# A change to a kernel

A Trainium2 kernel in Tile for eight cores. Each change is traced through the code before it is run; then its result is given, and at the end why.

## The inputs

From the reference program:

~~~python
kernel_name = 'mk_seq_preln_d1_jaxref_r4_e393f2'
~~~

The reference program's inputs, by name, type and shape, before any split over the cores:

~~~text
L0_attn_x: bfloat16 [32, 512, 256]
L0_attn_W_dq: bfloat16 [64, 256]
L0_attn_W_uq: bfloat16 [256, 64]
L0_attn_W_dkv: bfloat16 [64, 256]
L0_attn_W_uk: bfloat16 [256, 64]
L0_attn_W_uv: bfloat16 [256, 64]
L0_attn_W_o: bfloat16 [256, 256]
L0_ffn_weight: bfloat16 [256, 256]
L0_ffn_aux_weight1: bfloat16 [256, 256]
L0_ffn_aux_weight2: bfloat16 [256, 256]
L0_ffn_bias: bfloat16 [256]
~~~

## The kernel

This version passes the check below.

~~~python
from collections import defaultdict
from contextlib import ExitStack
from concourse import mybir
from concourse.kernels.custom_comms.operand import get_peer_info
from concourse.libnrt import PhysicalAddress, logical_to_physical_core_id
dt = mybir.dt
ALU = mybir.AluOpType
AF = mybir.ActivationFunctionType
AX = mybir.AxisListType
F16, F32, BF16 = dt.float16, dt.float32, dt.bfloat16
NB, T, C, NH, HD, KVL = 4, 512, 256, 16, 16, 64
NEG = -60000.0
EPS = 1e-5
def input_shard_spec():
    return {"L0_attn_x": (("core_a", "core_b", "hbm"), None, None)}
LAG = 10
NG = 6
NQ = 4 * NB
def kernel(tc, ins, outs):
    with ExitStack() as es:
        body(tc, ins, outs, es)
def to_rank0(arm):
    base = arm.logical - arm.logical % 8
    return get_peer_info(arm.pa, PhysicalAddress.from_phys(logical_to_physical_core_id(base, arm.node_id_4),
                                                           node_id=arm.node_id_4))
def body(tc, ins, outs, es):
    nc = tc.nc
    out = outs[0]
    x = ins["L0_attn_x"]
    ET = mybir.EngineType
    cst = es.enter_context(tc.sbuf_pool(name="cst", bufs=1))
    per = es.enter_context(tc.sbuf_pool(name="per", bufs=1))
    wk = es.enter_context(tc.sbuf_pool(name="wk", bufs=2))
    ptp = es.enter_context(tc.sbuf_pool(name="pt", bufs=5))
    psc = es.enter_context(tc.psum_pool(name="psc", bufs=2))
    pst = es.enter_context(tc.psum_pool(name="pst", bufs=4))
    es.enter_context(tc.manual_schedule(engines={ET.PE, ET.Activation, ET.DVE, ET.Pool, ET.SP}))
    def pm(shape, dtype, name):
        return pst.tile(shape, dtype, name=name, tag="b")
    xs = per.tile([128, NB, 4, C], BF16, name="xs")
    def load_x(b, js=range(4), eng=nc.sync):
        eng.dma_start(out=xs[:, b, js[0]:js[-1] + 1],
                      in_=x[b].rearrange("(j p) c -> p j c", p=128)[:, js[0]:js[-1] + 1])
    def load2(name, key, eng=nc.sync, copies=1):
        ap = ins[key].rearrange("(k p) m -> p k m", p=128)
        m = ap.shape[2]
        t = cst.tile([128, 2, copies * m], BF16, name=name)
        for i in range(copies):
            eng.dma_start(out=t[:, :, i * m:(i + 1) * m], in_=ap)
        return t
    load_x(0, range(0, 2))
    wuq = load2("wuq", "L0_attn_W_uq", nc.scalar)
    load_x(0, range(2, 4))
    wc = cst.tile([128, C], BF16, name="wc")
    nc.scalar.dma_start(out=wc[0:64], in_=ins["L0_attn_W_dq"][:, :])
    wuk = load2("wuk", "L0_attn_W_uk", nc.sync, 2)
    nc.scalar.dma_start(out=wc[64:128], in_=ins["L0_attn_W_dkv"][:, :])
    warm = cst.tile([128, 1], F32, name="warm")
    nc.vector.memset(warm[:], 0.0)
    nc.scalar.activation(out=warm[:], in_=warm[:], func=AF.Exp)
    onesb = cst.tile([128, 128], BF16, name="onesb")
    nc.vector.memset(onesb[:], 1.0)
    onesf = cst.tile([128, 512], F16, name="onesf")
    nc.vector.memset(onesf[:, 0:128], 1.0)
    nc.vector.memset(onesf[0:32, 128:512], 1.0)
    zer = cst.tile([32, 32], F16, name="zer")
    nc.vector.memset(zer[:], 0.0)
    mhalf = cst.tile([128, 4], F32, name="mhalf")
    nc.vector.memset(mhalf[:], -0.5)
    bsel = cst.tile([128, 128], BF16, name="bsel")
    nc.vector.memset(bsel[:], 0.0)
    nc.vector.memset(bsel[0:1, :], 1.0)
    biast = cst.tile([128, C], BF16, name="biast")
    nc.vector.memset(biast[:], 0.0)
    biasb = cst.tile([128, C], BF16, name="biasb")
    cmean = cst.tile([128, 128], F16, name="cmean")
    nc.vector.memset(cmean[:], 1.0 / C)
    def select(out, in_, pattern, base, cm, op, fill):
        nc.gpsimd.affine_select(out=out, in_=in_, pattern=pattern, base=base, channel_multiplier=cm,
                                compare_op=op, fill=fill)
    identb = cst.tile([128, 128], BF16, name="identb")
    select(identb[:], onesb[:], [[1, 128]], 0, -1, ALU.is_equal, 0.0)
    ident = cst.tile([128, 128], F16, name="ident")
    select(ident[:], onesf[:, 0:128], [[1, 128]], 0, -1, ALU.is_equal, 0.0)
    codes = cst.tile([128, 2, 544], F16, name="codes")
    sel = codes[:, 0, 0:512].rearrange("p (i t) -> p i t", i=4)
    tri = codes[:, 0, 512:544]
    selT = codes[:, 1, 0:512].rearrange("p (i t) -> p i t", i=4)
    triT = codes[:, 1, 512:544]
    BIG = 1024
    def fine_codes():
        one = onesf[0:32].rearrange("p (i t) -> p i t", i=4)
        select(sel[0:32], one, [[-32, 4], [1, 128]], 1, -1, ALU.is_equal, 0.0)
        select(sel[0:32], sel[0:32], [[-32, 4], [1, 128]], 1, BIG, ALU.is_ge, 1.0)
        select(tri[0:32], zer[:], [[-1, 32]], -1, 1, ALU.is_ge, NEG)
    def fine_codes_t():
        one = onesf[0:32].rearrange("p (i t) -> p i t", i=4)
        select(selT[0:32], one, [[-32, 4], [1, 128]], -1, -1, ALU.is_equal, 0.0)
        select(selT[0:32], selT[0:32], [[32, 4], [-1, 128]], 32 + 31 * BIG, -BIG, ALU.is_ge, 1.0)
        select(triT[0:32], zer[:], [[1, 32]], -1, -1, ALU.is_ge, NEG)
    def spread_codes(h):
        for r in range(1, 4):
            nc.sync.dma_start(out=codes[32 * r:32 * r + 32, h], in_=codes[0:32, h])
    fine_codes()
    spread_codes(0)
    onesk = cst.tile([128, 1], F32, name="onesk")
    nc.vector.tensor_reduce(out=onesk[:], in_=ident[:, 16:128:32], axis=AX.X, op=ALU.add)
    qPs = [per.tile([128, 4, T], F16, name=f"qP{u}") for u in range(2)]
    kPs = [per.tile([128, 4, T], F16, name=f"kP{u}") for u in range(2)]
    wcT = cst.tile([128, 2, 128], F16, name="wcT")
    WU = cst.tile([128, C], F16, name="WU")
    WP = cst.tile([128, 128], F16, name="WP")
    nc.vector.memset(WP[:].bitcast(F32), 0.0)
    G = cst.tile([64, 128], F16, name="G")
    veff = cst.tile([128, C], F16, name="veff")
    WF = cst.tile([128, 2, C], F16, name="WF")
    def pad_heads(ps):
        nc.vector.tensor_copy(out=WP[ps].rearrange("p (r d) -> p r d", d=32)[:, :, 0:16],
                              in_=WU[ps, 0:64].rearrange("p (r d) -> p r d", d=16))
    def transp2(src, dst):
        p = pm([128, 2, 2, 128], BF16, "tp")
        for a in range(2):
            for k in range(2):
                nc.tensor.transpose(p[:, a, k], src[:, k, a * 128:(a + 1) * 128], identb[:])
        nc.scalar.copy(out=dst[:], in_=p[:].rearrange("p a k m -> p a (k m)"))
    def contract(lhs, rhs, n=C):
        p = pm([lhs.shape[2], n], F32, "wp")
        for k in range(2):
            nc.tensor.matmul(p[:], lhsT=lhs[:, k], rhs=rhs[:, k], start=(k == 0), stop=(k == 1))
        return p
    def full(lhs, rhs):
        p = pm([128, 2, C], F32, "wp")
        for m in range(2):
            for k in range(2):
                nc.tensor.matmul(p[:, m], lhsT=lhs[:, k, m * 128:(m + 1) * 128], rhs=rhs[:, k],
                                 start=(k == 0), stop=(k == 1))
        return p
    def ln_stats(src, j, mv, nm):
        st = wk.tile([128, 6], F32, name="st" + nm)
        nc.vector.bn_stats(out=st[:], in_=src[:, j])
        nc.vector.bn_aggr(out=mv[:, j], in_=st[:])
    def ln_rstd(mv, nm, js=slice(0, 4), rs=None):
        if rs is None:
            rs = wk.tile([128, 4], F32, name="rs" + nm)
        nc.vector.tensor_scalar(out=rs[:, js], in0=mv[:, js, 1], scalar1=EPS, scalar2=None, op0=ALU.add)
        nc.gpsimd.tensor_tensor(out=rs[:, js], in0=rs[:, js], in1=mhalf[:, js], op=ALU.pow)
        return rs
    def ln_apply(eng, xn, src, j, mv, rs):
        eng.tensor_scalar(out=xn[:, j], in0=src[:, j], scalar1=mv[:, j, 0:1],
                          scalar2=rs[:, j:j + 1], op0=ALU.subtract, op1=ALU.mult)
    def ln_transpose(xn, xnT, copy, js=range(4)):
        n = len(js) * 128
        pT = pm([128, 2, n], F16, "xT")
        for i, j in enumerate(js):
            for k in range(2):
                nc.tensor.transpose(pT[:, k, i * 128:(i + 1) * 128], xn[:, j, k * 128:(k + 1) * 128], ident[:])
        copy(out=xnT[:, :, js[0] * 128:js[0] * 128 + n], in_=pT[:])
    state = {}
    def a_alloc(b):
        state[b] = dict(
            qP=qPs[b % 2], kP=kPs[b % 2],
            mv=wk.tile([128, 4, 2], F32, name="mv1"),
            xn=wk.tile([128, 4, C], F16, name="xn1"),
            xnT=wk.tile([128, 2, T], F16, name="xnT1"),
            u=wk.tile([128, 2, 2, T], F16, name="u"),
            cT=wk.tile([128, T], F16, name="cT"),
            V=wk.tile([128, 4, NH, 17], F16, name="V", bufs=3),
            x2=wk.tile([128, 4, C], F16, name="x2", bufs=3),
        )
        nc.gpsimd.memset(state[b]["V"][:, :, :, 16:17], 1.0)
        return state[b]
    def a_latent(b, copy, ts=slice(0, T)):
        s = state[b]
        n = ts.stop - ts.start
        p = pm([128, n], F32, "pj")
        for k in range(2):
            nc.tensor.matmul(p[:], lhsT=wcT[:, k], rhs=s["xnT"][:, k, ts], start=(k == 0), stop=(k == 1))
        copy(out=s["cT"][:, ts], in_=p[:])
    def a_first(b):
        s = state[b]
        ps = [pm([128, T], F32, "pj") for _ in range(2)]
        for i, p in enumerate(ps):
            rows = slice(64 * i, 64 * i + 64)
            nc.tensor.matmul(p[:], lhsT=WP[rows], rhs=s["cT"][rows], start=True, stop=True,
                             tile_position=(64 * i, 0))
        nc.vector.tensor_copy(out=s["qP"][:, 0], in_=ps[0][:])
        nc.scalar.activation(out=s["kP"][:, 0], in_=ps[1][:], func=AF.Identity, bias=onesk[:])
    def a_heads(b, a):
        s = state[b]
        ps = [pm([128, T], F32, "pj") for _ in range(2)]
        for i, p in enumerate(ps):
            rows = slice(64 * i, 64 * i + 64)
            nc.tensor.matmul(p[:], lhsT=WU[rows, a * 128:(a + 1) * 128], rhs=s["cT"][rows], start=True, stop=True,
                             tile_position=(64 * i, 0))
        for i, p in enumerate(ps):
            nc.scalar.copy(out=s["u"][:, i, a], in_=p[:])
    def a_place(b, i, q, slots=slice(0, 2), eng=nc.sync):
        s = state[b]
        dst = s["kP"] if i else s["qP"]
        for r in (2, 3, 0, 1):
            eng.dma_start(out=dst[32 * r:32 * r + 16, q:4:2][:, slots],
                          in_=s["u"][64 * q + 16 * r:64 * q + 16 * r + 16, i, slots])
    def a_v(b, s2):
        s = state[b]
        p = pm([128, 2, C], F32, "pj")
        for i in range(2):
            st = 2 * s2 + i
            nc.tensor.matmul(p[:, i], lhsT=s["cT"][64:128, st * 128:(st + 1) * 128], rhs=veff[64:128],
                             start=True, stop=True, tile_position=(64, 0))
        nc.scalar.copy(out=s["V"][:, 2 * s2:2 * s2 + 2, :, 0:16], in_=p[:].rearrange("p s (h d) -> p s h d", h=NH))
    def score(p, b, r, g, j):
        qP, kP = state[b]["qP"], state[b]["kP"]
        rs = slice(32 * r, 32 * r + 32)
        kr = slice(32 * r, 32 * r + 16)
        yield lambda: nc.tensor.matmul(p[:], lhsT=qP[kr, g, j * 128:(j + 1) * 128], rhs=kP[kr, g, 0:(j + 1) * 128],
                                       start=True, stop=False, tile_position=(32 * r, 0))
        for i in range(4):
            c0 = j * 128 + 32 * i
            yield lambda i=i, c0=c0: nc.tensor.matmul(p[:, c0:c0 + 32], lhsT=sel[rs, i], rhs=tri[rs],
                                                      start=False, stop=(i == 3), tile_position=(32 * r, 0))
    def reduce_max(out, in_):
        nc.vector.tensor_reduce(out=out, in_=in_, axis=AX.X, op=ALU.max, negate=True)
    def b_unit(n, k, nM):
        b, g = divmod(n, 4)
        p = psc.tile([128, 2, T], F32, name="sc")
        if k < 4:
            j, r0 = 3 - k // 2, 2 * (k % 2)
            w = 128 * (j + 1)
            ls = [list(score(p[:, h, 0:w], b, r0 + h, g, j)) for h in range(2)]
            return ls, lambda: reduce_max(nM[:, r0:r0 + 2, j], p[:, :, 0:w])
        r0 = 2 * (k % 2)
        ls = [list(score(p[:, h, 0:256], b, r0 + h, g, 1)) + list(score(p[:, h, 256:384], b, r0 + h, g, 0))
              for h in range(2)]
        def fin():
            reduce_max(nM[:, r0:r0 + 2, 1], p[:, :, 0:256])
            reduce_max(nM[:, r0:r0 + 2, 0], p[:, :, 256:384])
        return ls, fin
    def b_finish(n, nM):
        b, g = divmod(n, 4)
        pT = pm([16, 128], F16, "mT")
        nc.tensor.transpose(pT[:], nM[:].rearrange("p r j -> p (r j)"), ident[:])
        mT = wk.tile([16, 128], F16, name="mTs")
        nc.scalar.copy(out=mT[:], in_=pT[:])
        for r in (2, 3, 0, 1):
            nc.sync.dma_start(out=state[b]["qP"][32 * r + 16:32 * r + 17, g, :].rearrange("p (j t) -> p j t", j=4),
                              in_=mT[4 * r:4 * r + 4, :])
    UNITS = (((0, 0, 512),), ((1, 128, 512), (3, 384, 512)), ((2, 256, 512),))
    HALVES = (((0, 0, 256), (1, 128, 256)), ((0, 256, 512), (1, 256, 512)), ((2, 256, 512), (3, 384, 512)))
    def units_of(n):
        return HALVES if n == NQ - 1 else UNITS
    def score_t(p, b, unit, r, g):
        qP, kP = state[b]["qP"], state[b]["kP"]
        rs = slice(32 * r, 32 * r + 32)
        kr = slice(32 * r, 32 * r + 17)
        off = 0
        for i, t0, t1 in unit:
            diag = t0 == 128 * i
            yield lambda i=i, off=off, t0=t0, t1=t1, diag=diag: nc.tensor.matmul(
                p[:, off:off + t1 - t0], lhsT=kP[kr, g, i * 128:(i + 1) * 128], rhs=qP[kr, g, t0:t1],
                start=True, stop=not diag, tile_position=(32 * r, 0))
            for c in range(4) if diag else ():
                c0 = off + 32 * c
                yield lambda c=c, c0=c0: nc.tensor.matmul(
                    p[:, c0:c0 + 32], lhsT=selT[rs, c], rhs=triT[rs],
                    start=False, stop=(c == 3), tile_position=(32 * r, 0))
            off += t1 - t0
    def c_pair(n, ui, rr, heads, wide):
        b, g = divmod(n, 4)
        unit = units_of(n)[ui]
        tot = sum(t1 - t0 for _, t0, t1 in unit)
        e = ptp.tile([128, 2, 512], F16, name=f"e{ui}")
        if wide:
            pp = psc.tile([128, 2, T], F32, name="sc")
            ps = [pp[:, 0], pp[:, 1]]
        else:
            ps = [pm([128, T], F32, "st")[:] for _ in range(2)]
        for h, r in enumerate(rr):
            off = 0
            for i, t0, t1 in unit:
                for t in range(t0, t1, 128):
                    heads[r][i, t // 128] = e[:, h, off:off + 128]
                    off += 128
        def fin():
            if wide:
                nc.scalar.activation(out=e[:, :, 0:tot], in_=pp[:, :, 0:tot], func=AF.Exp)
            else:
                for h in range(2):
                    nc.scalar.activation(out=e[:, h, 0:tot], in_=ps[h][:, 0:tot], func=AF.Exp)
        return [list(score_t(ps[h], b, unit, r, g)) for h, r in enumerate(rr)], fin
    def pv(n, heads, po, rr, js=range(4)):
        b, g = divmod(n, 4)
        V = state[b]["V"]
        for j in js:
            for r in rr:
                for i in range(j + 1):
                    nc.tensor.matmul(po[:, j - js[0], r, :], lhsT=heads[r][i, j], rhs=V[:, i, 4 * g + r, :],
                                     start=(i == 0), stop=(i == j))
    def pv_out(n, po, eng, js=range(4)):
        b, g = divmod(n, 4)
        gs = slice(64 * g, 64 * g + 64)
        jj = slice(js[0], js[-1] + 1)
        m = len(js)
        rec = wk.tile([128, m, 4, 1], F32, name=f"rec{m}")
        nc.vector.reciprocal(out=rec[:], in_=po[:, :, :, 16:17])
        y = wk.tile([128, m, 64], F32, name=f"y{m}")
        nc.vector.tensor_tensor(out=y[:].rearrange("p j (h d) -> p j h d", h=4),
                                in0=po[:, :, :, 0:16], in1=rec[:].broadcast_to([128, m, 4, 16]), op=ALU.mult)
        eng.tensor_tensor(out=state[b]["x2"][:, jj, gs], in0=y[:], in1=xs[:, b, jj, gs], op=ALU.add)
    def d_alloc(b):
        state[b].update(
            mv2=wk.tile([128, 4, 2], F32, name="mv2"),
            xn2=wk.tile([128, 4, C], F16, name="xn2"),
            xnT2=wk.tile([128, 2, T], F16, name="xnT2"),
            th=wk.tile([128, 4, C], F16, name="th"),
            ob=per.tile([128, 4, C], BF16, name=f"ob{b}"),
        )
    def d_ffn(b, s2, eng):
        s = state[b]
        p = pm([128, 2, C], F32, "pj")
        for i in range(2):
            j = 2 * s2 + i
            for k in range(2):
                nc.tensor.matmul(p[:, i], lhsT=s["xnT2"][:, k, j * 128:(j + 1) * 128], rhs=WF[:, k],
                                 start=(k == 0), stop=False)
            nc.tensor.matmul(p[:, i], lhsT=bsel[:], rhs=biast[:], start=False, stop=True)
        sl = slice(2 * s2, 2 * s2 + 2)
        nc.scalar.activation(out=s["th"][:, sl], in_=p[:], func=AF.Tanh)
        eng.tensor_tensor(out=s["ob"][:, sl], in0=s["th"][:, sl], in1=s["x2"][:, sl], op=ALU.add)
    PIECES = [(b, (0, 1, 2, 3)) for b in range(NB - 1)] + [(NB - 1, (0, 1)), (NB - 1, (2, 3))]
    land = [per.tile([128, 7, len(js) * C], BF16, name=f"land{i}") for i, (b, js) in enumerate(PIECES)]
    cc = es.enter_context(tc.collective(replica_groups=[list(range(8))], shared_outs=[t[:] for t in land],
                                        sems=len(PIECES)))
    def mine(i):
        b, js = PIECES[i]
        return state[b]["ob"][:, js[0]:js[-1] + 1]
    def send(i):
        for arm in tc.SwitchCoreId([ET.Pool], n=128):
            rank = arm.logical % 8
            if rank:
                to = to_rank0(arm)
                cc.remote_dma(land[i][:, rank - 1], mine(i).rearrange("p j c -> p (j c)"), remote_sem=cc.sems[i],
                              pid=to.peer_pid, routing_id=to.peer_routing_id, dma_engine_mask=to.peer_dma_mask)
            else:
                cc.wait_entry_barrier(synchronizes=[land[i][:]])
                total = 0
                for r in range(1, 8):
                    peer = PhysicalAddress.from_phys(logical_to_physical_core_id(arm.logical + r, arm.node_id_4),
                                                     node_id=arm.node_id_4)
                    total += bin(get_peer_info(peer, arm.pa).peer_dma_mask).count("1")
                cc.wait_inc(cc.sems[i], total, acquire=[land[i][:]])
    def store(i):
        b, js = PIECES[i]
        for arm in tc.SwitchCoreId([ET.SP], n=128):
            if arm.logical % 8 == 0:
                for r in range(8):
                    nc.sync.dma_start(
                        out=out[NB * r + b].rearrange("(j p) c -> p j c", p=128)[:, js[0]:js[-1] + 1],
                        in_=land[i][:, r - 1].rearrange("p (j c) -> p j c", j=len(js)) if r else mine(i))
    s0 = a_alloc(0)
    p = pm([128, 2, 128], BF16, "tp")
    for k in range(2):
        nc.tensor.transpose(p[:, k], wc[:, k * 128:(k + 1) * 128], identb[:])
    nc.scalar.copy(out=wcT[:], in_=p[:])
    p = pm([64, 2, 128], BF16, "tp")
    for k in range(2):
        nc.tensor.transpose(p[:, k], wuq[:, k], identb[:])
    nc.scalar.mul(out=WU[0:64], in_=p[:].rearrange("p k m -> p (k m)"), mul=0.25)
    p = contract(wuq, wuk, 128)
    nc.scalar.copy(out=G[:], in_=p[:])
    rs = None
    for js in (range(0, 2), range(2, 4)):
        for j in js:
            ln_stats(xs[:, 0], j, s0["mv"], "1")
        rs = ln_rstd(s0["mv"], "1", slice(js[0], js[-1] + 1), rs)
    for j in range(4):
        ln_apply(nc.vector, s0["xn"], xs[:, 0], j, s0["mv"], rs)
    nc.gpsimd.memset(kPs[1][:], 1.0)
    fine_codes_t()
    spread_codes(1)
    ln_transpose(s0["xn"], s0["xnT"], nc.scalar.copy, range(0, 2))
    p = pm([128, C], F32, "wp")
    nc.tensor.matmul(p[:], lhsT=G[:], rhs=wc[0:64], start=True, stop=True)
    nc.scalar.copy(out=WU[64:128], in_=p[64:128])
    ln_transpose(s0["xn"], s0["xnT"], nc.vector.tensor_copy, range(2, 4))
    for h in range(2):
        a_latent(0, nc.scalar.copy, slice(256 * h, 256 * h + 256))
    pad_heads(slice(0, 64))
    pad_heads(slice(64, 128))
    a_first(0)
    wuv = load2("wuv", "L0_attn_W_uv", nc.sync, 2)
    wo = load2("wo", "L0_attn_W_o")
    load_x(1)
    w1 = load2("w1", "L0_ffn_weight")
    w2 = load2("w2", "L0_ffn_aux_weight1")
    w3 = load2("w3", "L0_ffn_aux_weight2")
    bias = ins["L0_ffn_bias"].rearrange("(o c) -> o c", o=1)
    nc.sync.dma_start(out=biast[0:1, :], in_=bias)
    nc.sync.dma_start(out=biasb[:], in_=bias.broadcast_to([128, C]))
    load_x(2)
    load_x(3)
    fill = defaultdict(list)
    pe_fill = set()
    def at(g, fn, pe=False):
        fill[g].append(fn)
        if pe:
            pe_fill.add(fn)
    woT = cst.tile([128, 2, C], BF16, name="woT")
    w1T = cst.tile([128, 2, C], BF16, name="w1T")
    W12T = cst.tile([128, 2, C], F16, name="W12T")
    def fold(dst, mk, rows=slice(0, 128)):
        p = mk()
        nc.scalar.copy(out=dst[rows], in_=p[rows])
    def center_wf():
        p = pm([128, C], F32, "wp")
        for k in range(2):
            nc.tensor.matmul(p[:], lhsT=cmean[:], rhs=WF0[:, k], start=(k == 0), stop=(k == 1))
        for k in range(2):
            nc.vector.tensor_tensor(out=WF[:, k], in0=WF0[:, k], in1=p[:], op=ALU.subtract)
    WF0 = cst.tile([128, 2, C], F16, name="WF0")
    at(0, lambda: nc.gpsimd.memset(kPs[0][:, 1:4], 1.0))
    at(0, lambda: a_heads(0, 0))
    at(0, lambda: a_heads(0, 1))
    at(0, lambda: a_place(0, 0, 1))
    at(0, lambda: a_place(0, 1, 1, eng=nc.scalar))
    at(1, lambda: a_place(0, 0, 0, slice(1, 2)))
    at(1, lambda: a_place(0, 1, 0, slice(1, 2)))
    at(3, lambda: transp2(wo, woT))
    at(5, lambda: fold(veff, lambda: contract(wuv, woT), slice(64, 128)))
    at(8, lambda: a_v(0, 0))
    at(9, lambda: a_v(0, 1))
    at(18, lambda: transp2(w1, w1T))
    at(20, lambda: fold(W12T, lambda: full(w2, w1T)))
    at(21, lambda: fold(WF0, lambda: full(W12T, w3)))
    at(27, center_wf)
    for b in range(1, NB):
        g0 = 24 * (b - 1)
        at(g0 + 2, lambda b=b: a_alloc(b))
        for j in range(4):
            at(g0 + 2 + j, lambda b=b, j=j: ln_stats(xs[:, b], j, state[b]["mv"], "1"))
        at(g0 + 5, lambda b=b: state[b].update(rs=ln_rstd(state[b]["mv"], "1")))
        for j in range(4):
            at(g0 + 5, lambda b=b, j=j: ln_apply(nc.gpsimd, state[b]["xn"], xs[:, b], j, state[b]["mv"],
                                                 state[b]["rs"]))
        at(g0 + 9, lambda b=b: ln_transpose(state[b]["xn"], state[b]["xnT"], nc.scalar.copy), True)
        at(g0 + 10, lambda b=b: a_latent(b, nc.scalar.copy), True)
        for a in range(2):
            at(g0 + 12 + a, lambda b=b, a=a: a_heads(b, a), True)
        for k, (q, i) in enumerate(((0, 0), (0, 1), (1, 0), (1, 1))):
            at(g0 + (13, 15, 19, 21)[k], lambda b=b, q=q, i=i: a_place(b, i, q))
        for s2 in range(2):
            at(g0 + 33 + s2, lambda b=b, s2=s2: a_v(b, s2), True)
    for b in range(NB - 1):
        g0 = 24 * (b + 1) + LAG + 2
        at(g0, lambda b=b: d_alloc(b))
        for j in range(4):
            at(g0 + 1 + j, lambda b=b, j=j: ln_stats(state[b]["x2"], j, state[b]["mv2"], "2"))
        at(g0 + 4, lambda b=b: state[b].update(rs2=ln_rstd(state[b]["mv2"], "2")))
        for j in range(4):
            at(g0 + 4, lambda b=b, j=j: ln_apply(nc.gpsimd, state[b]["xn2"], state[b]["x2"], j, state[b]["mv2"],
                                                 state[b]["rs2"]))
        at(g0 + 9, lambda b=b: ln_transpose(state[b]["xn2"], state[b]["xnT2"], nc.scalar.copy), True)
        for s2 in range(2):
            at(g0 + 11 + s2, lambda b=b, s2=s2: d_ffn(b, s2, nc.gpsimd), True)
        at(g0 + 12, lambda b=b: send(b))
        at(min(g0 + 20, NG * NQ + LAG - 2), lambda b=b: store(b))
    nMs, heads = {}, {}
    pos = {}
    def pv_piece(n, half):
        if half == 0:
            pos[n] = pm([128, 4, 4, 17], F32, "po")
        pv(n, heads[n], pos[n], (2 * half, 2 * half + 1))
        if half == 1:
            pv_out(n, pos[n], nc.gpsimd if n < NQ - 2 else nc.vector)
    for n in range(NQ):
        at(NG * n + NG, lambda n=n: b_finish(n, nMs[n]))
        for half in range(2) if n < NQ - 1 else ():
            at(NG * n + LAG + NG + half, lambda n=n, half=half: pv_piece(n, half), True)
    bl = NB - 1
    last = {}
    def l_attend(h):
        js = range(2 * h, 2 * h + 2)
        po = pm([128, 2, 4, 17], F32, "po")
        pv(NQ - 1, heads[NQ - 1], po, (2, 3, 0, 1), js)
        pv_out(NQ - 1, po, nc.vector, js)
        s = state[bl]
        ln_transpose(s["x2"], s["xnT2"], nc.scalar.copy if h else nc.vector.tensor_copy, js)
        quad_stats(3, js)
        for j in js:
            nc.vector.bn_aggr(out=s["mv2"][:, j], in_=last["st"][:, j].rearrange("p q s -> p (q s)"))
        last["rs"] = ln_rstd(s["mv2"], "2", slice(2 * h, 2 * h + 2), last.get("rs"))
    def l_ffn(h):
        s = state[bl]
        js = range(2 * h, 2 * h + 2)
        p = pm([128, 2, C], F32, "pj")
        for i, j in enumerate(js):
            for k in range(2):
                nc.tensor.matmul(p[:, i], lhsT=s["xnT2"][:, k, j * 128:(j + 1) * 128], rhs=WF[:, k],
                                 start=(k == 0), stop=(k == 1))
        for i, j in enumerate(js):
            nc.vector.scalar_tensor_tensor(out=last["hs"][:, j], in0=p[:, i], scalar=last["rs"][:, j:j + 1],
                                           in1=biasb[:], op0=ALU.mult, op1=ALU.add)
        sl = slice(2 * h, 2 * h + 2)
        nc.scalar.activation(out=s["th"][:, sl], in_=last["hs"][:, sl], func=AF.Tanh)
        nc.vector.tensor_tensor(out=s["ob"][:, sl], in0=s["th"][:, sl], in1=s["x2"][:, sl], op=ALU.add)
        send(NB - 1 + h)
    def quad_stats(g, js):
        for j in js:
            nc.vector.bn_stats(out=last["st"][:, j, g], in_=state[bl]["x2"][:, j, 64 * g:64 * g + 64])
    def l_alloc():
        d_alloc(bl)
        last["hs"] = wk.tile([128, 4, C], F16, name="hs")
        last["st"] = wk.tile([128, 4, 4, 6], F32, name="st3")
    end = NG * NQ + LAG
    at(end - 16, l_alloc)
    for g in range(3):
        at(NG * (4 * bl + g) + LAG + NG + 2, lambda g=g: quad_stats(g, range(4)))
    at(end - 4, lambda: l_attend(0))
    at(end - 2, lambda: l_ffn(0))
    for gi in range(NG * NQ + LAG):
        lists, fins = [], []
        if gi < NG * NQ:
            n, k = divmod(gi, NG)
            if k == 0:
                nMs[n] = wk.tile([128, 4, 4], F16, name="nM")
            ls, fin = b_unit(n, k, nMs[n])
            lists += ls
            fins.append(fin)
        ci = gi - LAG
        if 0 <= ci < NG * NQ:
            n, k = divmod(ci, NG)
            if k == 0:
                heads[n] = [{} for _ in range(4)]
            ls, fin = c_pair(n, k // 2, (2, 3) if k % 2 == 0 else (0, 1), heads[n], gi >= NG * NQ)
            lists += ls
            fins.append(fin)
        split = len(lists) == 4 and any(fn in pe_fill for fn in fill[gi - 1])
        for part in ((lists[:2], lists[2:]) if split else (lists,)):
            while any(part):
                for l in part:
                    if l:
                        l.pop(0)()
        for fin in fins:
            fin()
        for fn in fill[gi]:
            fn()
    l_attend(1)
    l_ffn(1)
    for h in range(2):
        store(NB - 1 + h)
~~~

## The check

Each version is built for the chip and then run in the instruction-level simulator with its race detector on. The run must end, and the outputs must be finite and agree with the reference within bounds. A version can fail by a data race, a semaphore race, a deadlock, NaN or inf, wrong values, a read of memory that it has not written, or a refusal by the build. The simulator fills memory that was never written with NaN and refuses most reads of bytes that still belong to an earlier tile. Tile gives a tile its slot at its first write; tiles of one tag take their slots in the order in which the code first writes them, while other ready work may be reordered; a deadlock over slots is found when the kernel is built. The race detector takes semaphore waits and drains, with what follows from them, as order. Queue order serves between TensorE's matmuls and transposes, except in the row-tile case below; on another engine it does not order a compute instruction's write after an earlier compute instruction's read, whatever the distance. It also counts as data races, when nothing orders them, two engines on one PSUM bank and 32-partition quadrant, reads included; two matmuls from different row tiles of one tiling mode into one bank and quadrant; and two Pool instructions in which different Q7 cores both read or both write the same 16 partitions, the cores being counted from each operand's start partition. A wait on an engine's compute instruction covers its earlier compute instructions. Most reads of SBUF or PSUM bytes last written under another tensor's name are refused, padding included.

## Change 1, to the kernel above

~~~diff
--- before.py
+++ after.py
@@ -387,17 +387,6 @@
     pad_heads(slice(0, 64))
     pad_heads(slice(64, 128))
     a_first(0)
-    wuv = load2("wuv", "L0_attn_W_uv", nc.sync, 2)
-    wo = load2("wo", "L0_attn_W_o")
-    load_x(1)
-    w1 = load2("w1", "L0_ffn_weight")
-    w2 = load2("w2", "L0_ffn_aux_weight1")
-    w3 = load2("w3", "L0_ffn_aux_weight2")
-    bias = ins["L0_ffn_bias"].rearrange("(o c) -> o c", o=1)
-    nc.sync.dma_start(out=biast[0:1, :], in_=bias)
-    nc.sync.dma_start(out=biasb[:], in_=bias.broadcast_to([128, C]))
-    load_x(2)
-    load_x(3)
     fill = defaultdict(list)
     pe_fill = set()
     def at(g, fn, pe=False):
@@ -417,6 +406,19 @@
         for k in range(2):
             nc.vector.tensor_tensor(out=WF[:, k], in0=WF0[:, k], in1=p[:], op=ALU.subtract)
     WF0 = cst.tile([128, 2, C], F16, name="WF0")
+    late = {}
+    def late_loads():
+        late["wuv"] = load2("wuv", "L0_attn_W_uv", nc.sync, 2)
+        late["wo"] = load2("wo", "L0_attn_W_o")
+        load_x(1)
+        late["w1"] = load2("w1", "L0_ffn_weight")
+        late["w2"] = load2("w2", "L0_ffn_aux_weight1")
+        late["w3"] = load2("w3", "L0_ffn_aux_weight2")
+        bias = ins["L0_ffn_bias"].rearrange("(o c) -> o c", o=1)
+        nc.sync.dma_start(out=biast[0:1, :], in_=bias)
+        nc.sync.dma_start(out=biasb[:], in_=bias.broadcast_to([128, C]))
+        load_x(2)
+        load_x(3)
     at(0, lambda: nc.gpsimd.memset(kPs[0][:, 1:4], 1.0))
     at(0, lambda: a_heads(0, 0))
     at(0, lambda: a_heads(0, 1))
@@ -424,29 +426,31 @@
     at(0, lambda: a_place(0, 1, 1, eng=nc.scalar))
     at(1, lambda: a_place(0, 0, 0, slice(1, 2)))
     at(1, lambda: a_place(0, 1, 0, slice(1, 2)))
-    at(3, lambda: transp2(wo, woT))
-    at(5, lambda: fold(veff, lambda: contract(wuv, woT), slice(64, 128)))
-    at(8, lambda: a_v(0, 0))
-    at(9, lambda: a_v(0, 1))
-    at(18, lambda: transp2(w1, w1T))
-    at(20, lambda: fold(W12T, lambda: full(w2, w1T)))
-    at(21, lambda: fold(WF0, lambda: full(W12T, w3)))
+    at(1, late_loads)
+    at(9, lambda: transp2(late["wo"], woT))
+    at(10, lambda: fold(veff, lambda: contract(late["wuv"], woT), slice(64, 128)))
+    at(11, lambda: a_v(0, 0))
+    at(13, lambda: a_v(0, 1))
+    at(18, lambda: transp2(late["w1"], w1T))
+    at(20, lambda: fold(W12T, lambda: full(late["w2"], w1T)))
+    at(21, lambda: fold(WF0, lambda: full(W12T, late["w3"])))
     at(27, center_wf)
     for b in range(1, NB):
         g0 = 24 * (b - 1)
-        at(g0 + 2, lambda b=b: a_alloc(b))
+        g1 = g0 + (2 if b == 1 else 0)
+        at(g1, lambda b=b: a_alloc(b))
         for j in range(4):
-            at(g0 + 2 + j, lambda b=b, j=j: ln_stats(xs[:, b], j, state[b]["mv"], "1"))
-        at(g0 + 5, lambda b=b: state[b].update(rs=ln_rstd(state[b]["mv"], "1")))
+            at(g1 + j, lambda b=b, j=j: ln_stats(xs[:, b], j, state[b]["mv"], "1"))
+        at(g1 + 3, lambda b=b: state[b].update(rs=ln_rstd(state[b]["mv"], "1")))
         for j in range(4):
-            at(g0 + 5, lambda b=b, j=j: ln_apply(nc.gpsimd, state[b]["xn"], xs[:, b], j, state[b]["mv"],
+            at(g1 + 3, lambda b=b, j=j: ln_apply(nc.gpsimd, state[b]["xn"], xs[:, b], j, state[b]["mv"],
                                                  state[b]["rs"]))
-        at(g0 + 9, lambda b=b: ln_transpose(state[b]["xn"], state[b]["xnT"], nc.scalar.copy), True)
-        at(g0 + 10, lambda b=b: a_latent(b, nc.scalar.copy), True)
+        at(g1 + 10, lambda b=b: ln_transpose(state[b]["xn"], state[b]["xnT"], nc.scalar.copy), True)
+        at(g1 + 11, lambda b=b: a_latent(b, nc.scalar.copy), True)
         for a in range(2):
-            at(g0 + 12 + a, lambda b=b, a=a: a_heads(b, a), True)
+            at(g1 + 13 + a, lambda b=b, a=a: a_heads(b, a), True)
         for k, (q, i) in enumerate(((0, 0), (0, 1), (1, 0), (1, 1))):
-            at(g0 + (13, 15, 19, 21)[k], lambda b=b, q=q, i=i: a_place(b, i, q))
+            at(g0 + (15, 16, 19, 21)[k], lambda b=b, q=q, i=i: a_place(b, i, q))
         for s2 in range(2):
             at(g0 + 33 + s2, lambda b=b, s2=s2: a_v(b, s2), True)
     for b in range(NB - 1):
@@ -458,10 +462,10 @@
         for j in range(4):
             at(g0 + 4, lambda b=b, j=j: ln_apply(nc.gpsimd, state[b]["xn2"], state[b]["x2"], j, state[b]["mv2"],
                                                  state[b]["rs2"]))
-        at(g0 + 9, lambda b=b: ln_transpose(state[b]["xn2"], state[b]["xnT2"], nc.scalar.copy), True)
+        at(g0 + 10, lambda b=b: ln_transpose(state[b]["xn2"], state[b]["xnT2"], nc.scalar.copy), True)
         for s2 in range(2):
-            at(g0 + 11 + s2, lambda b=b, s2=s2: d_ffn(b, s2, nc.gpsimd), True)
-        at(g0 + 12, lambda b=b: send(b))
+            at(g0 + 12 + s2, lambda b=b, s2=s2: d_ffn(b, s2, nc.gpsimd), True)
+        at(g0 + 13, lambda b=b: send(b))
         at(min(g0 + 20, NG * NQ + LAG - 2), lambda b=b: store(b))
     nMs, heads = {}, {}
     pos = {}
@@ -513,7 +517,7 @@
     end = NG * NQ + LAG
     at(end - 16, l_alloc)
     for g in range(3):
-        at(NG * (4 * bl + g) + LAG + NG + 2, lambda g=g: quad_stats(g, range(4)))
+        at(max(NG * (4 * bl + g) + LAG + NG + 2, 99), lambda g=g: quad_stats(g, range(4)))
     at(end - 4, lambda: l_attend(0))
     at(end - 2, lambda: l_ffn(0))
     for gi in range(NG * NQ + LAG):
~~~

### Trace

1. The hunks in order.
- Hunk 1 removes the SP queue loads of `wuv`, `wo`, `xs[:, 1..3]`, `w1`, `w2`, `w3`, `biast[0:1]` and `biasb` that followed `a_first(0)`.
- Hunk 2 puts those loads, in the same order, into `late_loads`, with the weights kept in the dict `late`.
- Hunk 3 runs `late_loads` at fill 1 and moves `transp2(wo)` 3→9, the `veff` fold 5→10 and `a_v(0, ·)` 8, 9→11, 13. It adds `g1` (2 for b=1, else g0). `a_alloc` and the LN steps use g1; the transpose goes to g1+10, `a_latent` to g1+11 and `a_heads` to g1+13+a. `a_place` goes to g0+15, 16, 19, 21. Buffers include `xn1`, `xnT1`, `cT`, `u`, `V`, `qP` and `kP`.
- Hunk 4 moves the second transpose to g0+10, `d_ffn` to g0+12, 13 and `send` to g0+13.
- Hunk 5 floors the `quad_stats` index at 99.

2. Hunks 1 and 2: could a reader precede a moved load? `late_loads` is in `fill[1]`, run at gi=1. The first readers are `ln_stats(xs[:, 1], 0, ...)` at gi=2, `transp2(late["wo"], woT)` at 9, `contract(late["wuv"], woT)` at 10, and `late["w1"]`, `late["w2"]`, `late["w3"]` at 18, 20 and 21. Each lambda looks up `late` when run, so the keys exist by then. `biast` is zeroed earlier by `nc.vector.memset(biast[:], 0.0)`; its row 0 load is at 1 and its first reader is `d_ffn(0, 0)` at 36+12=48. `biasb` is read only in `l_ffn`. Tile derives the waits from those tile accesses, and the `cst` tiles are fully covered by their loads, `biast` by its memset and its row 0 load. This closes.

3. Hunk 3, batch 0: does V exist before P·V? `fold(veff, ...)` is at 10 and `a_v(0, 0)` and `a_v(0, 1)` are at 11 and 13. `pv_piece(0, 0)` is at LAG+NG = 16, with V[:, 0..3] complete. The ones column comes from the Pool memset in `a_alloc(0)`. This closes.

4. Hunk 3, slots of `wk` (bufs=2, `V` and `x2` 3). `a_alloc(2)` now comes at 24 and `a_alloc(3)` at 48. Would batch 3's `V` memset at 48 need batch 0's slot while it is still read? Batch 0's last `pv_piece` is n=3, half 1: 18+10+6+1 = 35, already issued. `cT` for b=2 is written at 24+11=35 over b=0's slot, last read at 13. `cT` for b=3 is written at 59 over b=1's, last read by `a_v(1, 1)` at 34. `u` for b=3 is written at 61 over b=1's, last read by `a_place` at 21. All the last readers precede the new writers in code order, so there is no slot cycle.

5. Hunk 3, the chain within a batch. For b=2, g0=g1=24: LN statistics 24 to 27, `ln_apply` 27, transpose 34, `a_latent` 35, `a_heads` 37 and 38, `a_place` 39, 40, 43, 45. For b=3, with 48: `a_heads` 61 and 62, `a_place` 63, 64, 67, 69. Both have their heads finished before the first placement.

6. The same chain for b=1, where g0=0 but g1=2: transpose 12, `a_latent` 13, `a_heads(1, 0)` 15, `a_heads(1, 1)` 16. The placements are keyed on g0, not g1: `a_place(1, 0, 0)` at 15, `a_place(1, 1, 0)` at 16, then 19 and 21. Does the placement at 15 need what `a_heads(1, 1)` makes at 16?

7. The lines: `a_heads` ends with `nc.scalar.copy(out=s["u"][:, i, a], in_=p[:])`, so call a=0 writes only `u[:, 0:2, 0]`. `a_place` has the default `slots=slice(0, 2)` and reads `in_=s["u"][64 * q + 16 * r:64 * q + 16 * r + 16, i, slots]`. The batch loop passes no `slots`: `a_place(b, i, q)`. With q=0, i=0 it therefore reads `u[0:64, 0, 0:2]`, both values of a. `fill[15]` holds `a_heads(1, 0)`, then `a_place(1, 0, 0)`; the half `u[0:64, 0, 1]` has no writer before gi=16.

8. Might an earlier event fill that half? Batch 0's `u` is another slot: the tag has bufs=2, and `a_heads(0, ·)` is at 0, so batch 1's `u`, first written at 15, takes the second slot. No memset touches `u`. Nothing else is named `u`, and the slot has no earlier tile. Tile adds a wait only on writes already traced, so the SP DMA waits for the a=0 copy alone; the later ACT write of a=1 is merely held behind the read. The bytes at the time of the DMA are therefore never written, on every schedule. The old indices escaped this: `a_heads` at 12 and 13, with `a_place` at 13 registered after it. The second placement, at 16, comes after `a_heads(1, 1)` in `fill[16]` and is sound.

9. What would follow: four DMAs at gi=15 copy 16 partitions by 2×512 fp16 each into `qP` of batch 1, slots 0 and 2. Slot 2 (g=2) would carry the fill value NaN into the scores of n=6, from gi=36. The read itself comes first.

10. Remaining hunks, briefly. Hunk 4: for b=0 `d_ffn` is at 48 and 49, and `send(0)` at 49 is appended after the second; the store is at 56. For b=2, g0=84: transpose 94, `d_ffn` 96 and 97, send 97, store min(104, 104). Order holds. Hunk 5: indices 99, 99 and 102 come after `l_alloc` at 90; group 2's x2 comes from n=14, half 1 at 101. `l_attend(0)` is at 102 and was registered later than `quad_stats(2, ...)`, so it follows it. This closes.

11. Weighing: one fault was found, in batch 1's first placement, and it depends only on code order. The forecast is a read of never-written `u` bytes at gi=15, with NaN in the scores as the consequence should that read be let through.

Verdict before the run: it reads memory that it has not written, or goes out of bounds (chance of passing: 4 in 100).

### Result

The version read memory that it had not written, or went out of bounds.

~~~text
concourse.bass_interp.WorkerFailure: Worker process crashed during simulation: 1 (exit code 1), 2 (exit code 1), 3 (exit code 1), 4 (exit code 1), 5 (exit code 1), 6 (exit code 1), 7 (exit code 1), 8 (exit code 1)
Worker 1 raised RuntimeError: Attempt to read data for sbuf tensor u_353 (id: 63) accessed memory that's partially uninitialized
(The other workers' errors are in this exception's `raised`, and on stderr.)
~~~

## Trying a fix

Steps 6 to 8 found it: the refused sbuf tensor `u_353` is likely batch 1's `u`, partly uninitialized when `a_place(1, 0, 0)` at 15 reads the half that `a_heads(1, 1)` writes at 16. The first placement must follow both copies; moving its 15 to 16 leaves the later transpose and heads alone.

~~~diff
--- before.py
+++ after.py
@@ -451,5 +451,5 @@
             at(g1 + 13 + a, lambda b=b, a=a: a_heads(b, a), True)
         for k, (q, i) in enumerate(((0, 0), (0, 1), (1, 0), (1, 1))):
-            at(g0 + (15, 16, 19, 21)[k], lambda b=b, q=q, i=i: a_place(b, i, q))
+            at(g0 + (16, 16, 19, 21)[k], lambda b=b, q=q, i=i: a_place(b, i, q))
         for s2 in range(2):
             at(g0 + 33 + s2, lambda b=b, s2=s2: a_v(b, s2), True)
~~~

In `fill[16]` the call `a_heads(1, 1)` is registered before both placements, so both halves of `u` are written and the DMAs wait for them. Batches 2 and 3 place first at 40 and 64, after their heads at 38 and 62 and before their scores at 48 and 72. No tile or PSUM slot is added. The rotation of tag `b` holds at 34 and 35: `po` and three more tiles make four. A hidden second fault is the remaining risk. Chance of passing: 90 in 100.

The patched version passed the check.

The run confirms that the read of `u` is gone and that no second fault was hidden behind it; the patched version was not run on a chip. The patch cures the fault. It gives up spacing: both q=0 placements now share a fill, and batches 2 and 3 place first at 40 and 64, not 39 and 63, which they did not need. By the same reading, keying the placements on `g1` would also serve, with offsets of at least 14 that keep each placement before the scores that read it.

## Why change 1 failed

The message reports a read of a partly unwritten `u`, and the code order explains it: a read takes only what was issued before it, and Tile cannot wait for a later write. Before the change one base, `g0`, keyed both the heads and the placements.

A chip would be harmed (not run): the DMA would copy whatever the unwritten half holds into head group 2 of batch 1's `qP`, giving wrong scores there; group 0 gets the right data.

The trace in hindsight. The forecast was right. Steps 6 and 7 decided it, and both hold.

The counts of step 4 hold on a recount: `V` has three slots, so batch 3 reuses batch 0's, last read at 35; `cT` for b=2 is written at 35 over a slot last read by `a_v(0, 1)` at 13; `u` for b=3 is written at 61 over a slot last read at 21.

The failing run bears out step 8: no earlier writer fills the missing half. The patched version, which moves only the first placement of batches 1, 2 and 3, passed.

To carry over. When a schedule change gives producers a new base index, recompute for every batch each consumer still keyed on the old base, and compare the slice each producer call writes with the slice the consumer's defaults read.
